# A change to a kernel

A Trainium2 kernel in raw Bass. Each change is traced through the code before it is run; then its result is given, and at the end why.

## The inputs

From the reference program:

~~~python
kernel_name = 'mk_macaron_d1_jaxref_r8_aa1f4d'
~~~

The reference program's inputs, by name, type and shape:

~~~text
L0_attn_x: float32 [4, 512, 256]
L0_attn_W_in: float32 [256, 256]
L0_attn_W_out: float32 [256, 256]
L0_attn_log_A: float32 [32, 8]
L0_attn_W_dt: float32 [32, 256]
L0_attn_b_dt: float32 [32]
L0_ffn_gate_w: float32 [16, 256]
L0_ffn_gate_b: float32 [16]
L0_ffn_w1_shared: float32 [256, 176]
L0_ffn_w2_shared: float32 [176, 256]
L0_ffn_w3_shared: float32 [256, 176]
L0_ffn_w1_routed: float32 [16, 256, 176]
L0_ffn_w2_routed: float32 [16, 176, 256]
L0_ffn_w3_routed: float32 [16, 256, 176]
~~~

## The kernel

This version passes the check below. Parts that the changes do not touch are left out, as marked.

~~~python
import concourse.bass as bass
from concourse import mybir
from contextlib import ExitStack
import numpy as np
B, T, D = 4, 512, 256
H = 176
NE, TOPK = 16, 4
HEADS = 32
P = 128
N = B * T
NT = N // P
DC = D // P
HC = H // 2
HB = H - P
HD = P + 64
NSLOT_MAX = (N * TOPK + NE * (P - 1)) // P
UN = 4
NS = NSLOT_MAX
NT_TE = -(-NS // UN) * UN
STEPS = NT + NS
LAG_X, LAG_H, LAG_E, LAG_T, LAG_Y = 0, 2, 1, 4, 6
NHD, NHA = 4, 2
PHASE_HIGHS = {9: (4, 0), 11: (4, 1), 13: (5, 0), 14: (5, 1)}
DVE_UP = (0, 1)
POOL_UP = tuple(e for e in range(NE) if e not in DVE_UP)
LAG_HID = 5
NG = NT // 4
EARLY_TILES = (12, 14)
EARLY = [t * TOPK for t in EARLY_TILES]
ROWS = 6
XG = (8, 16)
# ... lines 32 to 37 stand in the diff
SHARED_BEHIND = (0, 5, 13, 21, 32)
MEASURED = 8
SCALED = ((0, 8), (8, EARLY_TILES[0]))
TABLE_AFTER = 75
SH_BEFORE, SH_ENDS, SH_LAST = 1, 12, NT
HID_AHEAD = 6
SUMS_AFTER = {13: (0, 1, 2), 14: (3, 4, 5, 6), 15: (7,)}
CHAIN_HIGHS = {1: (6, 7, 8, 9), 5: (10,), 8: (11,)}
PICK_HIGHS = {0: 12, 2: 13, 4: 14, 6: 15}
LATE_AFTER = (6, 8, 10, 12)
ROUTED = ((0, NT - 3), (NT - 3, NT))
LAST_SILU = NT - 4
X_GROUPS = ((0, 4), (4, 8), (8, NT))
EPS = 1e-5
ROUND = float(2 ** 23 * P)
W13 = DC * 2 * H
W2C = 2 * D
WE = W13 + W2C
GS = 2 * H + NE
WSH = DC * GS + W2C
MT = 2
CHUNKS = [(t, t + MT) for t in range(0, NT - MT, MT)] + [(t, t + 1) for t in range(NT - MT, NT)]
NMC = len(CHUNKS)
POOL_CHUNKS = 3
NEXT = [(0, NT - MT), (NT - MT, NT)]
M_LAG = 6
MAMBA_E = 12
MW = 3 * DC * D
UP_AGAIN = [sum(e >= MAMBA_E for e in u) for u in (DVE_UP, POOL_UP)]
SET_SIGMOID, SET_SQRT, SET_LN_EXP, SET_SILU = 2, 3, 6, 18
C_ID, C_TOK, C_IE, C_SEG, C_ONE, C_GB, C_MB = 0, 128, 144, 160, 176, 177, 193
NCST = C_MB + 4
H_TRI, H_ONE, H_I4 = 0, 128, 256
H_EV = H_I4 + TOPK * P
NHCST = H_EV + 2
def build(nc, x_d, w13r_d, w2r_d, w13s_d, w2s_d, wm_d, cst_d, hcst_d, out_d):
    f32, f32r, f16, i32, u32 = (mybir.dt.float32, mybir.dt.float32r, mybir.dt.float16,
                                mybir.dt.int32, mybir.dt.uint32)
    ALU = mybir.AluOpType
    ACT = mybir.ActivationFunctionType
    AX = mybir.AxisListType
    ds = bass.ds
    ctx = ExitStack()
    with ctx:
        def sb(name, shape, dt=f32):
            return ctx.enter_context(nc.sbuf_tensor(name, shape, dt))
        def sem(name):
            return ctx.enter_context(nc.semaphore(name))
        xn_dram = nc.dram_tensor("xn_scratch", (N, D), f32, kind="Internal").ap()
        sh_dram = nc.dram_tensor("shared_scratch", (N, D), f32, kind="Internal").ap()
        hid_dram = nc.dram_tensor("shared_hidden", (N, H), f32, kind="Internal").ap()
        ys_dram = nc.dram_tensor("ys_scratch", (NS * P, D), f32, kind="Internal").ap()
        w_base = -(-nc.sbuf_base // 32) * 32
        w_routed = sb("w_routed", [P, NE, 2, WE], f32r)
        w_shared = sb("w_shared", [P, 2, WSH], f32r)
        raw_routed = [nc.alloc_sbuf_tensor_at(f"raw_routed{g}", [P, 2, 2, WE], f32, offset=w_base + g * 4 * WE * 4)
                      for g in range(NE // 2)]
        raw_shared = nc.alloc_sbuf_tensor_at("raw_shared", [P, 2, WSH], f32, offset=w_base + NE * 2 * WE * 4)
        mroom = nc.alloc_sbuf_tensor_at("mamba_room", [P, (NE - MAMBA_E) * 2 * WE], f32, offset=w_base + MAMBA_E * 2 * WE * 4)
        stage = [sb("stage0", [P, WSH]), sb("stage1", [P, WE])]
        xres = sb("xres", [P, NT, D])
        r_base = -(-nc.sbuf_base // 32) * 32
        ring_r = sb("ring_r", [P, 2048], f32r)
        raw_ring = nc.alloc_sbuf_tensor_at("raw_ring", [P, 2048], f32, offset=r_base)
        ring_f = sb("ring_f", [P, 2048])
        x_base = -(-nc.sbuf_base // 32) * 32
        ring_x = sb("ring_x", [P, 1024], f32r)
        raw_x = nc.alloc_sbuf_tensor_at("raw_x", [P, 1024], f32, offset=x_base)
        xT = [[ring[:, (b * 2 + h) * 256:(b * 2 + h + 1) * 256] for h in range(2)] for ring in (ring_r, ring_x) for b in range(2)]
        hT = [[ring_r[:, 1024 + (b * 2 + h) * 256:1024 + (b * 2 + h + 1) * 256] for h in range(2)] for b in range(2)]
        ring_g = sb("ring_g", [P, (XG[0] - UN) * D])
        xg = [ring_f[:, k * D:(k + 1) * D] for k in range(UN)] + [ring_g[:, k * D:(k + 1) * D] for k in range(XG[0] - UN)]
        hid = [ring_f[:, 1024 + b * 2 * P:1024 + (b + 1) * 2 * P] for b in range(2)]
        up = [stage[1][:, 512 + b * H:512 + (b + 1) * H] for b in range(2)]
        yb = [ring_f[:, 1536 + b * D:1536 + (b + 1) * D] for b in range(2)]
        y_last = [xg[k] for k in (XG[0] - 1, UN, UN + 1)]
        ring_h = ring_f[:, :].bitcast(f16)
        oh = ring_h[:, 2048:3072].rearrange("p (t k e) -> p t k e", t=NT, k=TOPK)
        prod = ring_f[:, 0:1024].rearrange("p (t k e) -> p t k e", t=NT, k=TOPK)
        pickA = [ring_h[:, b * 512:(b + 1) * 512].rearrange("p (k s) -> p k s", k=TOPK) for b in range(3)]
        picks = ([ring_h[:, 1536 + b * TOPK * NS:1536 + (b + 1) * TOPK * NS] for b in range(4)]
                 + [stage[0][:, 336 + b * TOPK * NS // 2:336 + (b + 1) * TOPK * NS // 2].bitcast(f16) for b in range(2)])
# ... lines 120 to 141 left out
        tokidx = sb("tokidx", [P, NS], i32)
# ... lines 143 to 149 left out
        xg += ([raw_shared[:, h, b * D:(b + 1) * D] for h in range(2) for b in range(2)]
               + [r0(b * D, (b + 1) * D) for b in range(XG[1] - XG[0] - 4)])
# ... lines 152 to 164 left out
        current = ring_f[:, 528:528 + NE * NT + 1]
# ... lines 166 to 206 left out
        p_pre, p_tot, p_tok, p_te = (pb[0][:, 0:NT * NE], pb[0][:, NT * NE:2 * NT * NE], pb[1][:, 0:NS],
# ... lines 208 to 223 left out
        s_sy = sem("shared_sums")
        s_sa = sem("shared_added")
        s_we = [sem(f"experts_loaded{i}") for i in range(MAMBA_E // 2)]
        s_wf = [sem(f"late_expert_loaded{i}") for i in range(NE - MAMBA_E)]
        s_wm = sem("mamba_loaded")
        s_shi = sem("shared_high")
        s_slo = sem("shared_low")
        s_whi = sem("weights_high")
        s_whd = sem("weights_high_by_dve")
        s_wla = sem("weights_low_up")
        s_wlo = sem("weights_low_down")
        s_ln = sem("variances_ready")
        s_sd = sem("deviation_ready")
        s_nm = sem("norm_scales_ready")
        s_xn = sem("xn_ready")
        s_xw = [sem(f"xn_written{k}") for k in range(NG)]
        s_g = [sem(f"gathered{k}") for k in range(XG[1])]
        s_xt = sem("x_transposed")
        s_xhi = sem("xT_high")
        s_xlo = sem("xT_low")
        s_h = sem("hidden_sums")
        s_lg = sem("logits_copied")
        s_a = sem("hidden_first")
        s_m = sem("hidden_product")
        s_s = sem("hidden_silu")
        s_ht = sem("hidden_transposed")
        s_hhi = sem("hT_high")
        s_hlo = sem("hT_low")
        s_y = sem("y_sums")
        s_yo = sem("y_out")
        s_yw = [sem(f"y_written{b}") for b in range(2)]
        s_yl = [sem(f"last_y_written{k}") for k in range(YL)]
        s_sig = sem("sigmoid_ready")
        s_mem = sem("members_ready")
        s_cum = sem("counts_ready")
        s_pk = sem("picks_ready")
        s_pkb = sem("pick_tiles_ready")
        s_pka = sem("pick_slots_ready")
        s_pkd = sem("picks_used")
        s_te = sem("tile_ends_ready")
        s_ted = sem("tile_experts_summed")
        s_rt = sem("tile_experts_ready")
        s_ti = sem("token_indices_ready")
        s_cg = [sem(f"late_rows_gathered{b}") for b in range(LATE_WHOLE)]
        s_ct = [[sem(f"last_rows_gathered{b}_{q}") for q in range(TOPK)] for b in range(LATE - LATE_WHOLE)]
        s_sf = sem("shared_added_first")
        s_cd = sem("combined")
        s_er = [sem(f"early_row_fetched{r}") for r in range(ROWS)]
        s_ea = sem("early_added")
        s_wo = sem("mamba_out_loaded")
        s_dv = sem("dve_chain")
        s_fin = sem("layer_done")
        s_out = sem("out_written")
        m_s = {n: sem("m_" + n) for n in ("var2", "ln2", "r02", "scale2", "var", "ln", "r0", "scale", "xn", "xt", "xin", "xp", "xps", "z",
                                          "abs", "exp", "log", "sp", "a", "scan", "y", "res", "neg")}
        def tiles_of(k, ring):
            return -(-(NS - k) // ring)
        def highs(f, e):
            return e - NHD + 1 if f == 0 else NE - NHD + e - MAMBA_E + 1
        def combined_before(f, t):
            return TOPK * (f * LATE + max(0, t - EARLY_TILES[f]))
        def combined_to(f, t):
            pair = t // 2
            if tile_by_tile(f, pair):
                return combined_before(f, t + 1)
            return combined_before(f, 2 * pair) + 2 * (TOPK - 1) + t % 2 + 1
        def gathered(f, t, q):
            i = t - EARLY_TILES[0]
            return (s_cg[i], 16 * TOPK) if i < LATE_WHOLE else (s_ct[i - LATE_WHOLE][q], 16 * (f + 1))
        def scaled(c):
            early = EARLY_TILES[0] // MT
            return 1 + (c >= SCALED[0][1] // MT) if c < early else c - early + 1 + len(SCALED)
        def tiles_before(t):
            return min(NS, 4 * (t + 1) + NE - 1)
        def written(f, b, n):
            return 16 * (f * (NS - YL) // 2 + (min(n, NS - YL) - b + 1) // 2)
        def x_before(f, k):
            return tiles_of(k, XG[0]) if f and k < XG[0] else 0
        def early_after(f, n):
            return 43 + 9 * n // 11 if f else max(4 * (n // TOPK) + 35, 35 + 7 * n // 5)
        def early_step(f, n):
# ... lines 305 to 310 stand in the diff
            return p_hE[2 + n % 2 if n < 4 else n % 4]
        def steps_in_picks(t):
            first = SH_ENDS + t * (SH_LAST - SH_ENDS) // NT
            return range(first, SH_ENDS + (t + 1) * (SH_LAST - SH_ENDS) // NT)
        def group(f):
            return 16 * 4 * (f + 1)
        def tile_by_tile(f, pair):
            return f == 1 or pair == NT // 2 - 1
        def tiles(c):
            return range(*CHUNKS[c])
        def part(c, q, u=None):
            w = P * len(tiles(c))
            return slice(q * w, (q + 1) * w) if u is None else slice(q * w + u * P, q * w + (u + 1) * P)
        def whole(c):
            return slice(0, DC * P * len(tiles(c)))
        def at_end(stage, g):
            return lambda c: stage(g) if c == NMC - 1 else None
        def staggered(stages):
            for s in range(NMC + M_LAG):
                for lag, stage_of in stages:
                    if 0 <= s - lag < NMC:
                        stage_of(s - lag)
        block = ctx.enter_context(nc.Block())
        def step(i, c, count, stages):
            for lag, stage in stages:
                if isinstance(i, int) and not 0 <= c - lag < count:
                    continue
                stage(i, c - lag)
        def pipeline(eng, count, stages, un=UN, looped=None):
            last = max(lag for lag, _ in stages)
            depth = last + 2
            bodies = ((count if looped is None else max(looped, depth)) - depth) // un
            for c in range(depth):
                step(0, c, count, stages)
            if bodies:
                with eng.Fori(0, bodies) as i:
                    for c in range(depth, depth + un):
                        step(i, c, count, stages)
            for c in range(depth + bodies * un, count + last):
                step(0, c, count, stages)
        @block.sync
        def _(sp):
            x_v = x_d.rearrange("(t p) d -> p t d", p=P)
            for q in range(4):
                sp.dma_start(xres[:, 4 * q:4 * q + 4, :], x_v[:, 4 * q:4 * q + 4, :]).then_inc(s_x[q], 16)
                if q == 0:
                    sp.dma_start(cst[:, :], cst_d).then_inc(s_cst, 16)
                    sp.dma_start(raw_shared[:, 1, 0:DC * GS], w13s_d).then_inc(s_wsh, 16)
            sp.dma_start(w2_shared, w2s_d).then_inc(s_wsd, 16)
            sp.dma_start(hcst[:, :], hcst_d).then_inc(s_hcst, 16)
            def load_experts(g):
                e = slice(2 * g, 2 * g + 2)
                sp.dma_start(raw_routed[g][:, :, 1, 0:W13], w13r_d[e].rearrange("e p c -> p e c")).then_inc(s_we[g], 16)
                sp.dma_start(raw_routed[g][:, :, 1, W13:WE], w2r_d[e].rearrange("e p c -> p e c")
                             ).then_inc(s_we[g], 16)
            def load_late(e):
                lo = raw_routed[e // 2][:, e % 2, 1, :]
                sp.dma_start(lo[:, 0:W13], w13r_d[e]).then_inc(s_wf[e - MAMBA_E], 16)
                sp.dma_start(lo[:, W13:WE], w2r_d[e]).then_inc(s_wf[e - MAMBA_E], 16)
            def xn_out(f, t):
                sp.wait_ge(s_xn, f * NT + t + 1)
                sp.dma_start(xn_dram[t * P:(t + 1) * P, :], xn[f][t]).then_inc(s_xw[t // 4], 16)
            def y_out(f, i, c):
                j = i * UN + c
                sp.wait_ge(s_yo, f * NS + j + 1)
                sp.dma_start(ys_dram[ds(j * P, P), :], yb[c % 2]).then_inc(s_yw[c % 2], 16)
            def last_y_out(f, k):
                sp.wait_ge(s_yo, f * NS + NS - YL + k + 1)
                sp.dma_start(ys_dram[(NS - YL + k) * P:(NS - YL + k + 1) * P, :], y_last[k]).then_inc(s_yl[k], 16)
            def hid_out(f, t):
                sp.wait_ge(s_m, f * STEPS + t + 1)
                sp.dma_start(hid_dram[t * P:(t + 1) * P, :], hidk[t]).then_inc(s_hw[t // 4], 16)
            def shared_out(t):
                sp.wait_ge(s_eo, t + 1)
                sp.dma_start(sh_dram[t * P:(t + 1) * P, :], sh_out[t % 4]).then_inc(s_sw[t % 4], 16)
            def shared_in(t):
                if t >= 4:
                    sp.wait_ge(s_sf, t - 3)
                sp.dma_start(shared_rows[t % 4], sh_dram[t * P:(t + 1) * P, :]).then_inc(s_cs[t % 4], 16)
            def hid_in(t):
                if t >= len(hidb):
                    sp.wait_ge(s_st, (t - len(hidb)) // 2 + 1)
                sp.dma_start(hidb[t % len(hidb)], hid_dram[t * P:(t + 1) * P, :]).then_inc(s_hl[t // 2], 16)
            for g in range(MAMBA_E // 2):
                load_experts(g)
            for f in range(2):
                if f == 1:
                    sp.wait_ge(m_s["res"], NMC)
                for t in range(NT):
                    xn_out(f, t)
                    if f == 1 and t >= LAG_HID:
                        hid_out(f, t - LAG_HID)
                    if f == 0 and t in LATE_AFTER:
                        load_late(MAMBA_E + LATE_AFTER.index(t))
                for e in range(MAMBA_E if f else NE, NE):
                    load_late(e)
                for t in range(NT - LAG_HID if f else NT, NT):
                    hid_out(f, t)
                for t in range(NT if f == 0 else 0):
                    shared_out(t)
                for k in range(UN if f else 0):
                    y_out(f, 0, k)
                if f == 1:
                    for g in range(NG):
                        sp.wait_ge(s_hw[g], group(0))
                else:
                    sp.wait_ge(s_et, NT)
                    sp.wait_ge(s_rt, 1)
                    for b in range(4):
                        sp.wait_ge(s_sw[b], 16 * (NT // 4))
                    for r in range(NT // 4):
                        for t in range(4 * r, 4 * r + 4):
                            shared_in(t)
                        for j in range(SHARED_BEHIND[r], SHARED_BEHIND[r + 1]):
                            y_out(0, 0, j)
                    sp.wait_ge(s_sf, NT)
                    sp.dma_start(stage[0][:, 0:1024], wm_d[:, 0:1024]).then_inc(s_wm, 16)
                with sp.Fori(1 if f else SHARED_BEHIND[-1] // UN, NS // UN) as i:
                    for k in range(UN):
                        y_out(f, i, k)
                if f:
                    sp.wait_ge(s_xt, 2 * STEPS)
                for t in range(HID_AHEAD if f else 0):
                    hid_in(t)
                for k in range(YL):
                    last_y_out(f, k)
                if f == 0:
                    sp.wait_ge(s_ea, EARLY[0])
                    sp.dma_start(stage[1][:, 0:512], wm_d[:, 1024:MW]).then_inc(s_wo, 16)
                for t in range(HID_AHEAD if f else NT, NT):
                    hid_in(t)
            o_v = out_d.rearrange("(t p) d -> p t d", p=P)
            for t in range(NT):
                sp.wait_ge(s_sa, t // 2 + 1)
                if t >= EARLY_TILES[1]:
                    sp.wait_ge(s_cd, combined_to(1, t))
                sp.dma_start(o_v[:, t:t + 1, :], xres[:, t:t + 1, :]).then_inc(s_out, 16)
            sp.wait_ge(s_out, 16 * NT)
        @block.gpsimd
        def _(pool):
            def low(e, rows, cols):
                return pool.tensor_tensor(w_routed[0:rows, e, 1, cols], raw_routed[e // 2][0:rows, e % 2, 1, cols],
                                          w_routed[0:rows, e, 0, cols].bitcast(f32), ALU.subtract)
            def low_expert(f, e):
                if f == 0 and e < NHD:
                    pool.wait_ge(s_whd, e + 1)
                else:
                    pool.wait_ge(s_whi, highs(f, e))
                low(e, P, slice(W13, WE)).then_inc(s_wlo, 1)
                if e in POOL_UP:
                    low(e, P, slice(0, W13)).then_inc(s_wlo, 1)
            def norm(f, t):
                for n, (first, _) in enumerate(X_GROUPS):
                    if f == 0 and t == first:
                        pool.wait_ge(s_nm, n + 1)
                if f == 1:
                    pool.wait_ge(m_s["scale2"], 1 if t < NEXT[0][1] else 2)
                    if t == 0:
                        pool.wait_ge(s_cd, combined_to(0, NT - 1))
                    if t == NT // 2:
                        pool.wait_ge(m_s["res"], NMC)
# ... lines 472 to 479 stand in the diff
            def fetch_early(f, n):
                t, q = divmod(n, TOPK)
                if q == 0:
                    for b in range(2):
# ... lines 484 to 492 stand in the diff
                for k in range(YL):
                    if NS - YL + k < tiles_before(t):
# ... lines 495 to 500 stand in the diff
                                            ).then_inc(gathered(f, t, q)[0], 16)
            def normalise(c):
                pool.wait_ge(m_s["scale"], scaled(c))
                pool.wait_ge(m_s["xt"], c - 1)
                if c == NMC - POOL_CHUNKS:
                    pool.wait_ge(m_s["xn"], c)
                for q, t in enumerate(tiles(c)):
                    last = pool.tensor_scalar(m_xn[c % 2][:, q, :], xres[:, t, :], rstd[:, t:t + 1], nmr[:, t:t + 1],
                                              ALU.mult, ALU.add)
                last.then_inc(m_s["xn"], 1)
            for f in range(2):
                for t in range(NT):
                    norm(f, t)
                for e in range(0 if f == 0 else MAMBA_E, NE):
                    low_expert(f, e)
                pool.wait_ge(s_ti, f + 1)
                for g in range(NG):
                    pool.wait_ge(s_xw[g], group(f))
                for j in range(NS):
                    gather(f, j)
                    for n in range(EARLY[f]):
                        if early_after(f, n) == j:
                            fetch_early(f, n)
                for n in range(EARLY[f]):
                    if n >= IN_LOOP[f]:
                        fetch_early(f, n)
                pool.wait_ge(s_y, (f + 1) * NS)
                for t in range(EARLY_TILES[f], NT):
                    combine(f, t)
                for c in range(NMC - POOL_CHUNKS if f == 0 else NMC, NMC):
                    normalise(c)
        @block.scalar
        def _(act):
            def table(n):
                act.add_instruction(mybir.InstLoadActFuncSet(
                    name=nc.get_next_instruction_name(), act_func_set_id=n, engine=mybir.EngineType.Activation))
            def high_up(f, e):
                if e < MAMBA_E:
                    act.wait_ge(s_we[e // 2], 32)
                else:
                    act.wait_ge(s_wf[e - MAMBA_E], 32 * (f + 1))
                    g = (e - MAMBA_E + 2 * f) % NG
                    act.wait_ge(s_xw[g], group(f))
                    act.wait_ge(s_xt, f * STEPS + 4 * g + 4)
                act.activation(w_routed[:, e, 0, 0:W13], raw_routed[e // 2][:, e % 2, 1, 0:W13], ACT.Copy)
            def high_down(e):
                act.activation(w_routed[:, e, 0, W13:WE], raw_routed[e // 2][:, e % 2, 1, W13:WE], ACT.Copy
                               ).then_inc(s_whi, 1)
            def high_expert(f, e):
                high_up(f, e)
                high_down(e)
            def deviation(n, tt):
                act.wait_ge(s_ln, n + 1)
                act.activation(rstd[:, tt], rstd[:, tt], ACT.Sqrt).then_inc(s_sd, 1)
            def act_x(base):
                def stage(i, c):
                    n, b = base + i * UN + c, c % 2
                    act.wait_ge(s_xt, n + 1)
                    act.activation(xT[c % 4][0], p_xT[b][:, 0:DC * P], ACT.Copy).then_inc(s_xhi, 1)
                return stage
            def act_ht(f):
                def stage(i, c):
                    n, b = f * NS + i * UN + c, c % 2
                    act.wait_ge(s_ht, n + 1)
                    if f == 1 or not (isinstance(i, int) and c < 2):
                        act.wait_ge(s_y, n - 1)
                    act.activation(hT[b][0], p_hT[b][:, 0:2 * P], ACT.Copy).then_inc(s_hhi, 1)
                return stage
            def act_first(f, base):
                def stage(i, c):
                    n, b = i * UN + c, c % 2
                    act.wait_ge(s_h, base + n + 1)
                    act.activation(up[b], p_h[b][:, H:2 * H], ACT.Copy).then_inc(s_a, 1)
                return stage
            def act_slot_out(f):
                def stage(i, c):
                    b = c % 2
                    act.wait_ge(s_y, f * NS + i * UN + c + 1)
                    last = c - (NS - YL) if isinstance(i, int) else -1
                    if last < 0 and not (isinstance(i, int) and i * UN + c < 2):
                        act.wait_ge(s_yw[b], 16 * (f * ((NS - YL) // 2) + i * (UN // 2) + c // 2))
# ... lines 582 to 600 left out
            def xs_high(f, t):
                act.wait_ge(s_xt, f * STEPS + t + 1)
                if t >= 4:
                    act.wait_ge(s_h, f * STEPS + t - 3)
                act.activation(xT4[t % 4][0], p_xA[t % 4][:, 0:DC * P], ACT.Copy).then_inc(s_xhi, 1)
            def silu(f, t):
                act.wait_ge(s_h, f * STEPS + t + 1)
                act.activation(hidk[t], p_hA[t % 4][:, 0:H], ACT.Silu).then_inc(s_a, 1)
            def logits(f, t):
                act.wait_ge(s_h, f * STEPS + t + 1)
                act.activation(rawlg[:, t * NE:(t + 1) * NE], p_hA[t % 4][:, 2 * H:GS], ACT.Copy).then_inc(s_lg, 1)
            def sigmoid(f, n):
                first, end = ROUTED[n]
                act.wait_ge(s_lg, f * NT + end)
                act.activation(p_sig[n], rawlg[:, first * NE:end * NE], ACT.Sigmoid).then_inc(s_sig, 1)
# ... lines 616 to 630 left out
            def copy_hidden(pair):
                act.wait_ge(s_st, pair + 1)
                if pair >= 4:
                    act.wait_ge(s_sy, pair - 3)
# ... lines 635 to 643 left out
            for f in range(2):
                base = f * STEPS
# ... lines 646 to 700 left out
                pipeline(act, NS, [(LAG_H + 1, act_first(f, base)), (LAG_T + 1, act_ht(f)), (LAG_X, act_x(base)),
# ... lines 702 to 705 left out
                if f == 0:
# ... lines 707 to 738 left out
                    def x_in(c):
                        act.wait_ge(m_s["xt"], c + 1)
                        if c >= 2:
                            act.wait_ge(m_s["xp"], c - 1)
                        act.activation(m_xT[c % 2][:, whole(c)], q_xT[c % 2][:, whole(c)], ACT.Copy).then_inc(m_s["xin"], 1)
                    def xp_in(c):
                        act.wait_ge(m_s["xp"], c + 1)
# ... lines 746 to 777 left out
        def _(dve):
# ... lines 779 to 789 left out
            def variances(first, end):
                for t in range(first, end):
                    last = dve.bn_aggr(mv[:, t, :], stats[:, t, :])
                link(last)
                dve.tensor_scalar(rstd[:, first:end], mv[:, first:end, 1], EPS, None, ALU.add).then_inc(s_ln, 1)
            def scales(n, first, end):
                tt = slice(first, end)
# ... lines 797 to 807 left out
            def dve_ht(f):
                def stage(i, c):
                    b = c % 2
                    dve.wait_ge(s_hhi, f * NS + i * UN + c + 1)
# ... lines 812 to 822 left out
            def xs_low(f, t):
                dve.wait_ge(s_xhi, f * STEPS + t + 1)
                dve.tensor_tensor(xT4[t % 4][1], p_xA[t % 4][:, 0:DC * P], xT4[t % 4][0].bitcast(f32), ALU.subtract
                                  ).then_inc(s_xlo, 1)
            def product(f, t):
                dve.wait_ge(s_a, f * STEPS + t + 1)
# ... lines 829 to 842 left out
            def route_members(f):
# ... lines 844 to 846 left out
                for n, (first, end) in enumerate(ROUTED):
                    dve.wait_ge(s_sig, 2 * f + n + 1)
                    link(dve.tensor_tensor(lg[:, first:end, :], p_sig[n].rearrange("p (t e) -> p t e", e=NE),
                                           cst[:, C_GB:C_GB + NE].unsqueeze(1).broadcast_to((P, end - first, NE)), ALU.add))
                    for t in range(first, end):
                        last = dve.max(v8[:, t, :], lg[:, t, :])
                    link(last)
                    for t in range(first, end):
# ... lines 855 to 911 left out
            def pick(f, t):
# ... lines 913 to 915 left out
                if f == 1:
                    lo = lohi[:, q].unsqueeze(1)
                    hi = lohi[:, NT * TOPK + t * TOPK:NT * TOPK + (t + 1) * TOPK].unsqueeze(1)
                    dve.tensor_tensor(pickB4[t % 3], i4[:, 0:NS, :], hi.broadcast_to((P, NS, TOPK)), ALU.is_equal
# ... lines 920 to 923 left out
                dve.tensor_tensor(pickB[t % 3], i4[:, 0:NS, 0].unsqueeze(1).broadcast_to((P, TOPK, NS)),
                                  p_hii[:, q].unsqueeze(2).broadcast_to((P, TOPK, NS)), ALU.is_equal).then_inc(s_pkb, 1)
# ... lines 926 to 937 left out
            def add_early(f):
                def stage(i, c):
                    for n in range(EARLY[f]):
# ... lines 941 to 943 left out
            def row_added(f, n):
                t, r = n // TOPK, n % ROWS
                dve.wait_ge(s_er[r], 16 * rows_fetched(f, n))
                if n % TOPK:
                    dve.wait_ge(s_ea, f * EARLY[0] + n)
                elif f == 0:
# ... lines 950 to 998 left out
            def shared_sum(pair):
                xp = xres[:, 2 * pair:2 * pair + 2, :].rearrange("p o d -> p (o d)")
                dve.wait_ge(s_sy, pair + 1)
                if 2 * pair >= EARLY_TILES[1]:
                    dve.wait_ge(s_cd, combined_to(1, 2 * pair + 1))
                dve.scalar_tensor_tensor(xp, p_yS[pair % 4][:, :], 0.5, xp, ALU.mult, ALU.add).then_inc(s_sa, 1)
# ... lines 1005 to 1010 left out
            def newton_on(n, r, v, w, mean, shift, ready, count, done):
# ... lines 1012 to 1018 left out
                elif n == 2:
                    newton[0] = mark(dve.tensor_scalar(w, w, -0.5, 1.5, ALU.mult, ALU.add))
                elif n == 3:
# ... lines 1022 to 1040 left out
            for f in range(2):
                base = f * STEPS
# ... lines 1043 to 1080 left out
                pipeline(dve, NS, [(LAG_H + 1, dve_product(base)), (LAG_T + 1, add_early(f)), (LAG_T + 1, dve_ht(f)),
# ... lines 1082 to 1086 left out
                for n in range(EARLY[f]):
                    if early_step(f, n) >= NS + LAG_T + 1:
                        row_added(f, n)
                dve.wait_ge(s_ea, f * EARLY[0] + EARLY[f])
# ... lines 1091 to 1095 left out
                else:
# ... lines 1097 to 1133 left out
                    def scan(c):
# ... lines 1135 to 1139 left out
                        for q in range(DC):
                            qs = part(c, q)
                            end = part(c - 1, q).stop if c else 1
                            first = m_y[(c - 1) % 2][:, end - 1:end]
# ... lines 1144 to 1171 left out
        def _(pe):
# ... lines 1173 to 1178 left out
            def pe_experts(f):
                def stage(i, c):
                    if c % UN == 0:
                        pe.reg_load(e_reg[c // UN % 2], te[0:1, ds(i * XG[f] + c, UN)])
# ... lines 1183 to 1186 left out
            def pe_x(f, base):
                def stage(i, c):
                    b, k = c % 2, c % XG[f]
                    pe.wait_ge(s_g[k], 16 * (x_before(f, k) + i + c // XG[f] + 1))
                    pe.wait_ge(s_xlo, base + i * XG[f] + c - 1)
                    for q in range(DC):
                        last = pe.transpose(p_xT[b][:, q * P:(q + 1) * P], xg[k][:, q * P:(q + 1) * P], ident)
                    last.then_inc(s_xt, 1)
                return stage
            def pe_hidden(f, base):
                def stage(i, c):
                    n, b = base + i * XG[f] + c, c % 2
# ... lines 1199 to 1207 left out
            def pe_out(f):
                def stage(i, c):
                    n, b = f * NS + i * XG[f] + c, c % 2
# ... lines 1211 to 1221 left out
                    last.then_inc(s_y, 1)
                return stage
            def pe_ht(f, base):
                def stage(i, c):
                    n, b = base + i * XG[f] + c, c % 2
                    pe.wait_ge(s_s, f * NS + i * XG[f] + c + 1)
                    if f == 1 and isinstance(i, int) and c < 2:
                        pe.wait_ge(s_hlo, NS + c - 1)
# ... lines 1230 to 1233 left out
            def turn_x(f, t):
# ... lines 1235 to 1237 left out
                if t >= 4:
                    pe.wait_ge(s_xlo, f * STEPS + t - 3)
                for q in range(DC):
                    last = pe.transpose(p_xA[t % 4][:, q * P:(q + 1) * P], xn[f][t][:, q * P:(q + 1) * P], ident)
                last.then_inc(s_xt, 1)
            def hidden(f, t):
                pe.wait_ge(s_xlo, f * STEPS + t + 1)
                if t >= 4:
                    pe.wait_ge(s_m, f * STEPS + t - 3)
# ... lines 1247 to 1287 left out
            def shared_out(pair):
# ... lines 1289 to 1295 left out
                last.then_inc(s_sy, 1)
# ... lines 1297 to 1317 left out
            for f in range(2):
                base = f * STEPS
# ... lines 1320 to 1345 left out
                pipeline(pe, NS, [(LAG_X, pe_x(f, base)), (LAG_H, pe_hidden(f, base)), (LAG_Y, pe_out(f)),
                                  (LAG_E, pe_experts(f)), (LAG_T, pe_ht(f, base))], XG[f])
# ... lines 1348 to 1353 left out
                if f == 0:
# ... lines 1355 to 1371 left out
                    def inputs(c):
# ... lines 1373 to 1375 left out
                        by_channel(c, q_xp[c % 3], 0, m_xT[c % 2]).then_inc(m_s["xp"], 1)
# ... lines 1377 to 1439 left out
~~~

## The check

Each version is built for the chip and then run in the instruction-level simulator with its race detector on. The run must end, and the outputs must be finite and agree with the reference within bounds. A version can fail by a data race, a semaphore race, a deadlock, NaN or inf, wrong values, a read of memory that it has not written, or a refusal by the build. The simulator fills memory that was never written with NaN and refuses most reads of bytes that still belong to an earlier tile. The race detector takes semaphore waits and drains, with what follows from them, as order. Queue order serves between TensorE's matmuls and transposes, except in the row-tile case below; on another engine it does not order a compute instruction's write after an earlier compute instruction's read, whatever the distance. It also counts as data races, when nothing orders them, two engines on one PSUM bank and 32-partition quadrant, reads included; two matmuls from different row tiles of one tiling mode into one bank and quadrant; and two Pool instructions in which different Q7 cores both read or both write the same 16 partitions, the cores being counted from each operand's start partition. A wait on an engine's compute instruction covers its earlier compute instructions. Most reads of SBUF or PSUM bytes last written under another tensor's name are refused, padding included.

## Change 1, to the kernel above

~~~diff
--- before.py
+++ after.py
@@ -32,6 +32,8 @@
 YL = 3
 IN_LOOP = (32, 44)
 ADDED_FROM = 29
+LEADS = ((8, 3), (12, 4), (14, 5), (17, 6), (46, 7), (62, 6), (73, 5), (NS, 4))
+BEHIND_Y, GATED = (34, 24), (28, 40)
 LATE = NT - EARLY_TILES[0]
 LATE_WHOLE = LATE - 2
 SHARED_FIRST, SHARED_ROUND = 6, 8
@@ -305,6 +307,10 @@
             if n >= IN_LOOP[f]:
                 return NS + (n - IN_LOOP[f]) * 5 // 8
             return ADDED_FROM + 8 * n // 7 if f else early_after(f, n)
+        def lead(f, j):
+            if f == 0 or j < 17:
+                return next(k for end, k in LEADS if j < end)
+            return min(XG[1] - 1, j * 11 // 30 + 1) if j < 44 else min(XG[1] - 1, max(4, XG[1] - (j - 43) * 2 // 5))
         def rows_fetched(f, n):
             return f * -(-(EARLY[0] - n % ROWS) // ROWS) + n // ROWS + 1
         def turned(n):
@@ -472,8 +478,8 @@
                 pool.tensor_scalar(xn[f][t], xres[:, t, :], rstd[:, t:t + 1], nmr[:, t:t + 1], ALU.mult, ALU.add
                                    ).then_inc(s_xn, 1)
             def gather(f, j):
-                if j >= XG[f]:
-                    pool.wait_ge(s_xt, f * STEPS + NT + j - XG[f] + 1)
+                if j > lead(f, j):
+                    pool.wait_ge(s_xt, f * STEPS + NT + j - lead(f, j))
                 pool.indirect_dma_start(xg[j % XG[f]], None, xn_dram,
                                         bass.IndirectOffsetOnAxis(ap=tokidx[:, j:j + 1], axis=0)
                                         ).then_inc(s_g[j % XG[f]], 16)
@@ -484,9 +490,18 @@
                         pool.wait_ge(s_yw[b], written(f, b, tiles_before(t)))
                 if n >= ROWS:
                     pool.wait_ge(s_ea, f * EARLY[0] + n - ROWS + 1)
+                if n >= GATED[f]:
+                    pool.wait_ge(s_y, f * NS + min(NS, n + BEHIND_Y[f]))
                 pool.indirect_dma_start(early_rows[n % ROWS], None, ys_dram[0:tiles_before(t) * P, :],
                                         bass.IndirectOffsetOnAxis(ap=si[:, n:n + 1], axis=0)
                                         ).then_inc(s_er[n % ROWS], 16)
+            def beside(f, i):
+                if f == 0 and i % 4 == 2:
+                    pool.wait_ge(m_s["xp"], i // 4 + 1)
+                elif f == 0 and i % 4 == 0 and i:
+                    pool.wait_ge(m_s["z"], i // 4)
+                elif f == 1 and i % 2 == 0 and i >= 4:
+                    pool.wait_ge(s_sy, i // 2 - 1)
             def combine(f, t):
                 for b in range(2):
                     pool.wait_ge(s_yw[b], written(f, b, tiles_before(t)))
@@ -495,6 +510,7 @@
                         pool.wait_ge(s_yl[k], 16 * (f + 1))
                 for q in range(TOPK):
                     n = t * TOPK + q
+                    beside(f, n - EARLY[f])
                     room = (cgl if f else cg)[t - EARLY_TILES[0]]
                     pool.indirect_dma_start(room[:, q, :], None, ys_dram[0:tiles_before(t) * P, :],
                                             bass.IndirectOffsetOnAxis(ap=si[:, n:n + 1], axis=0)
~~~

### Trace

1. The hunks in order.
 - Constants: adds `LEADS`, `BEHIND_Y`, `GATED`. No memory.
 - `lead(f, j)`: a Python number for how far gathers run ahead. No memory.
 - `gather`: changes the wait on `s_xt` before the indirect DMA into `xg[j % XG[f]]`.
 - `fetch_early`: adds a wait on `s_y` before the DMA into `early_rows[n % ROWS]`.
 - `beside(f, i)`: waits on `m_s["xp"]`, `m_s["z"]` or `s_sy`.
 - `combine`: calls `beside` before each late row gather.

2. Sizes. N = 2048, NT = 16, NS = (8192 + 2032)//128 = 79, STEPS = 95, XG = (8, 16), EARLY = [48, 56], NMC = 7 + 2 = 9. `LEADS` ends in `(NS, 4)`. NS is defined above it, and j stops at 78, so `next(...)` always finds an entry for f = 0. For f = 1 and j < 17 the entries up to `(17, 6)` serve.

3. Does the new gather wait still protect slot reuse? Gather j overwrites the slot of tile j-XG. The old wait asked for `f*STEPS + NT + j - XG + 1`; the new one asks for `f*STEPS + NT + j - lead`. It is at least as strong exactly when lead ≤ XG-1. For f = 0 the largest lead is 7 and XG-1 = 7. For f = 1, both later formulas are capped by `min(XG[1] - 1, ...)` = 15. Sample values at f = 1: j=17 gives 187//30+1 = 7; j=43 gives min(15, 16) = 15; j=44 gives min(15, 16-0) = 15; j=78 gives max(4, 16-14) = 4. The skipped case j ≤ lead occurs only for j ≤ 3 at both f, where no slot has been reused within the round. No ordering is lost.

4. Can the tighter lead starve PE? `pe_x` for tile c waits for gather c, which waits for tile c-lead-1, and lead is at least 3. The gathers are issued in order, so the chain always steps back to an older tile. At the start, gather 4 needs `s_xt >= f*STEPS + 17`, which is tile 0, whose gather has no `s_xt` wait. Closed.

5. Can DVE block on an early row whose fetch now sits behind a later gather? The tail test `early_step(f, n) >= NS + LAG_T + 1` = 84 shows that `early_step` counts pipeline steps. For f = 0 the row is added at step j = `early_after`, after gather j, which needs tile j-lead-1 ≤ j-5. By that step DVE has served the older tiles, so it is met.

6. For f = 1 the step is 29 + 8n//7 and the gather is j = 43 + 9n//11. Pairs of required tile and DVE step:
 - n=0: j 43, lead 15, tile 27, step 29, as before the change.
 - n=5: j 47, lead 15, tile 31, step 34.
 - n=11: j 52, lead 13, tile 38, step 41.
 - n=20: j 59, lead 10, tile 48, step 51.
 - n=22: j 61, lead 9, tile 51, step 54.
 - n=31: j 68, lead 6, tile 61, step 64.
 - n=37: j 73, lead 4, tile 68, step 71.
 - n=43: j 78, lead 4, tile 73, step 78.

 PE's transpose of tile t waits for `s_xlo` of tile t-2, and the `pe_out` before it in PE order is tile t-7, whose `dve_ht` runs at DVE step t-2. With t ≤ step-2 both lie in DVE steps already finished. The declining lead was the likely deadlock, and the margin never falls under the old one at n=0.

7. The new `s_y` gate. The y of tile m needs `dve_ht(m)` at DVE step m+5.
 - f=0: n=28 waits for 62 (tile 61, DVE step 66) and is added at step 74. n=31 waits for 65 (tile 64, step 69), added at 78. n=39 waits for 73 (tile 72, step 77), added at 79+35//8 = 83. From n=40 the adds follow the whole pipeline; n ≥ 45 is capped at 79.
 - f=1: n=40 waits for 79+64 (tile 63, step 68), added at 74. n=43 waits for tile 66 (step 71), added at 78. n=51 waits for tile 74 (step 79), added at 83. n=52 to 55 come after the pipeline; n=55 is 79.

 Each needed `dve_ht` precedes the add, so DVE does not wait on itself. `min(NS, ...)` keeps the value reachable: 158 is the final count for f=1.

8. Does `s_y` reaching 79 depend on Pool or on SP being held? SP's wait for `s_ea` at f = 0 comes after all the `y_out` and `last_y_out` calls. All x gathers for n ≥ IN_LOOP fetches are already issued. Pool already waited for the full `s_y` before `combine`. Closed.

9. `beside` at f=1: i runs 0 to 7; i=4 waits for `s_sy >= 1`, i=6 for 2. `s_sy` is raised per pair, 8 in all, and `shared_sum` waits with `pair + 1`, so the count is not scaled by f. Pairs 0 and 1 touch tiles 0 to 3. Only pairs with `2 * pair >= 14` wait on `s_cd`, and `copy_hidden` needs `s_sy` only from pair 4. Pairs 0 and 1 do not need tiles 14 or 15 by any printed line.

10. `beside` at f=0: i runs 0 to 15. i=2, 6, 10, 14 wait for xp 1, 2, 3, 4; i=4, 8, 12 wait for z 1, 2, 3. The chunks concerned are 0 to 3, tiles 0 to 7. These tiles are early ones, with scale count `scaled(c)` = 1. Pool itself normalises only chunks 6 to 8, after `combine`. Could PE need chunk 6 before z of chunk 2 or xp of chunk 3? Only if z lagged its transpose by four steps or more, or xp by three. The PE stage list and the place of DVE's late adds are left out. `x_in` waits for `m_s["xp"]` of c-2 and `q_xp[c % 3]` rotates by three, which fits a short lag; this is not proof.

11. Races by added waits: every change to Pool is a stronger or extra wait, and no increment or operand is altered. Values only need to be reached; `s_xt` and `s_y` are raised on PE alone by the printed lines, and `xp` and `s_sy` by PE's matmuls. The incrementer of `z` is left out. PSUM and SBUF use do not change, and no new name is read from memory.

12. Weighing. Data safety is kept, because lead ≤ XG-1 everywhere. The only danger is a wait cycle. The printed loops clear it for `s_xt`, `s_y` and `s_sy`; the riskiest wait is `m_s["z"]` 3 and `m_s["xp"]` 4 inside `combine`, which concern chunks ahead of Pool's first, `NMC - POOL_CHUNKS` = 6. The tightest changed gather is closed by `max(4, XG[1] - (j - 43) * 2 // 5)` against `ADDED_FROM + 8 * n // 7`. The forecast is a pass, with a deadlock in the left-out mamba order as the remaining risk.

Verdict before the run: it passes the check (chance of passing: 84 in 100).

### Result

The version passed the check. It also gave the right result on a Trainium2 chip.

## Why change 1 passed

A near version failed with a data race:

~~~text
RaceCondition: Single-core race (core 0)
WRITE(stage0) without proper synchronization with prior op READ(stage0) which is PE instruction #2160, but this WRITE is only synchronized with PE instructions through #2146. The current op is SDMA packets on SWDGE queue 0 (qPoolDynamic) engines 0,1,2,3,4,5,6,7,8,9,10,11,12,13,14,15 (#189 on engine 0).
Prior Instruction I-9968 :  PE Matmult wait:S[xT_low]>=R[PE_tmp_9965] out=[dt.float32@bank0_set:[[512, 128], [1, 128]]] in=[dt.float32@cst_set:[[197, 128], [1, 128]], dt.float32@stage0_set:[[1248, 128], [1, 128]]] start_tensor_calc=True stop_tensor_calc=True is_transpose=True tile_size=(128, 128) tile_position=(0, 0) 
[cut]
~~~

From that version to this one:

~~~diff
--- before.py
+++ after.py
@@ -311,5 +311,5 @@
             if f == 0 or j < 17:
                 return next(k for end, k in LEADS if j < end)
-            return min(XG[1] - 1, j * 11 // 30 + 1) if j < 44 else max(4, XG[1] - (j - 43) * 2 // 5)
+            return min(XG[1] - 1, j * 11 // 30 + 1) if j < 44 else min(XG[1] - 1, max(4, XG[1] - (j - 43) * 2 // 5))
         def rows_fetched(f, n):
             return f * -(-(EARLY[0] - n % ROWS) // ROWS) + n // ROWS + 1
~~~

The easiest place to break is slot reuse in phase f = 1. Gather j overwrites the slot of tile j-16, so its wait must reach `f * STEPS + NT + j - 15`. The new wait `f * STEPS + NT + j - lead(f, j)` does so only while lead ≤ 15, and the outer `min(XG[1] - 1, ...)` in the last return of `lead` keeps it there. For f = 0 the largest entry is 7, equal to XG[0]-1.

The near version lacked that cap from j = 44 on. At j = 44 and 45, `(j - 43) * 2 // 5` is 0 and lead is 16. Gather 44 then waits for 139, which is tile 27, while its slot belongs to tile 28 and needs 140; gather 45 likewise stops one tile short. From j = 46 lead is at most 15.

The message fits: an SWDGE write into `stage0` is ordered only through PE #2146, while the transpose reading it is #2160. That these are gather 44 or 45 and tile 28 or 29 is likely, since the definition of `r0` is left out. The deciding rule, one slot per 16 tiles with a wait for the last reader, comes from the code; the message shows that the checker demands it. The passing version also ran correctly on the chip.

The trace in hindsight. Step 3 decided it: it reduced slot safety to lead ≤ XG-1 and took j = 44 as a sample, giving `min(15, 16-0)` = 15, exactly where the near version fails.

Step 11 is false in "every change to Pool is a stronger or extra wait": where lead is 7 at f = 0 or 15 at f = 1, as for j = 39 to 47, the wait is equal to the old one.

Step 10 left the `z` and `xp` order open ("this is not proof"), because the PE stage list is left out; the pass and the chip run settle that no deadlock arises there. The wait pairs of steps 6 and 7 recount correctly, but they too lean on left-out bodies.

To carry over. When a ring gather's fixed reuse distance is replaced by a computed lead, evaluate the formula at each branch boundary and check that it never exceeds the ring size less one.
